# Sandwich layer-norm causal attention and mixture-of-experts feed-forward over four batches

A Trainium2 kernel in raw Bass, and a series of changes to it. Each change is traced through the code, then its result is given.

For each of four batches the kernel computes layer norm, causal attention, a second layer norm, a top-two expert gate and a feed-forward layer of routed and shared experts. One pipelined body of 28 steps runs the feed-forward of batch `f = b - 1` and, in the gaps between its steps, the attention of batch `b`. The tensor engine writes the PSUM banks `SC`, `GB`, `UB`, `WB` and `DB`. ScalarE and the vector engine read them, GpSimd computes powers and low parts, and the sync engine issues the DMAs. Each engine has its own in-order program, and counting semaphores such as `g_ps`, `s_ready`, `h_ready`, `lo_ready` and `d_ps` order every hand-over of a bank or ring slot.

## The inputs

The reference program's inputs, by name, type and shape:

~~~text
L0_attn_x: float32 [4, 1024, 128]
L0_attn_Wq: float32 [128, 128]
L0_attn_bq: float32 [128]
L0_attn_Wk: float32 [128, 128]
L0_attn_bk: float32 [128]
L0_attn_Wv: float32 [128, 128]
L0_attn_bv: float32 [128]
L0_ffn_gate_w: float32 [8, 128]
L0_ffn_wg: float32 [8, 128, 176]
L0_ffn_wu: float32 [8, 128, 176]
L0_ffn_wd: float32 [8, 176, 128]
L0_ffn_swg: float32 [128, 352]
L0_ffn_swu: float32 [128, 352]
L0_ffn_swd: float32 [352, 128]
~~~

## The kernel

This version passes the check below. Parts that the changes do not touch are left out, as marked.

~~~python
from contextlib import ExitStack
import numpy as np
import concourse.bass as bass
from concourse import mybir
P = 128
NB, T, D = 4, 1024, 128
NT = T // P
HALF = 512
NH = T // HALF
TPH = HALF // P
NE, I, NS = 8, 176, 2
ROUTED, SHARED = NE * I, NS * I
FF = ROUTED + SHARED
NR = ROUTED // P
NC = -(-FF // P)
LASTC = FF - (NC - 1) * P
STEPS = NH * NC
ROUTED_STEPS = NH * NR
LAG_W, LAG_H, LAG_D = 1, 2, 4
SCORES_AT = 6
RING = 4
EPS = 1e-5
SCALE = float(D) ** -0.5
NEG = -1e30
UNITS = [(h, j) for h in range(NH) for j in range(TPH * (h + 1))]
NU = len(UNITS)
UNIT_COL = [max(0, P * j - HALF * h) for h, j in UNITS]
UNIT_AT = [sum(HALF - c for c in UNIT_COL[:u]) for u in range(NU)]
E_COLS = sum(HALF - c for c in UNIT_COL)
# ... lines 30 to 32 left out
ALU = mybir.AluOpType
ACT = mybir.ActivationFunctionType
AX = mybir.AxisListType
def rows(c):
    return LASTC if c == NC - 1 else P
def wb_count(k):
    return (k // NC) * NR + min(k % NC + 1, NR)
def sandwich(nc, x, Wq, bq, Wk, bk, Wv, bv, gate_w, wg, wu, wd, swg, swu, swd, out):
    ctx = ExitStack()
    with ctx:
        def sb(name, shape, dt=F32):
            return ctx.enter_context(nc.sbuf_tensor(name, shape, dt))
        def sem(name):
            return ctx.enter_context(nc.semaphore(name))
# ... lines 47 to 60 left out
        gw_s = sb("gw_s", [NE, P])
        A_h, A_l = sb("A_h", [P, P], F32R), sb("A_l", [P, P], F32R)
        wkbq_rep = sb("wkbq_rep", [P, P])
        wqbk = sb("wqbk", [P, 1])
        bqbk = sb("bqbk", [P, 1])
        gwT_s = sb("gwT_s", [P, NE])
        Wg_s, Wu_s, Wd_s = sb("Wg_s", [P, FF]), sb("Wu_s", [P, FF]), sb("Wd_s", [P, NC, P])
        Wg_h, Wg_l = sb("Wg_h", [P, FF], F32R), sb("Wg_l", [P, FF], F32R)
        Wu_h, Wu_l = sb("Wu_h", [P, FF], F32R), sb("Wu_l", [P, FF], F32R)
        Wd_h, Wd_l = sb("Wd_h", [P, NC, P], F32R), sb("Wd_l", [P, NC, P], F32R)
        X = sb("X", [P, NB, NT, P])
        Y = sb("Y", [P, NT, P])
        YT_h, YT_l = sb("YT_h", [P, T], F32R), sb("YT_l", [P, T], F32R)
        KK_h, KK_l = sb("KK_h", [P, T], F32R), sb("KK_l", [P, T], F32R)
        V = sb("V", [P, NT, P])
        VP = sb("VP", [P, NU, P])
        E = sb("E", [P, E_COLS])
        OT = sb("OT", [P, T])
# ... lines 79 to 103 left out
        cmp_eq = sb("cmp_eq", [P, NT, NE, NE])
        rank = sb("rank", [P, NT, NE])
        wsel = sb("wsel", [P, NT, NE])
        wn = sb("wn", [P, NT, NE])
        whl = sb("whl", [P, NT, 2, NE], F32R)
        wT = sb("wT", [2 * NE, T], F32R)
        S = sb("S", [P, 2, HALF])
        TU = sb("TU", [P, 2, HALF])
        H = sb("H", [P, RING, HALF])
        H_h, H_l = sb("H_h", [P, RING, HALF], F32R), sb("H_l", [P, RING, HALF], F32R)
        OF = sb("OF", [P, HALF])
        fst = sb("fst", [P, TPH, 6])
        fmu, fdif, fvs = sb("fmu", [P, TPH]), sb("fdif", [P, TPH]), sb("fvs", [P, TPH])
        fve = sb("fve", [P, TPH])
        frs = sb("frs", [P, TPH])
        FX = sb("FX", [P, TPH, P])
        def bank(name):
            return ctx.enter_context(nc.psum_tensor(name, [P, HALF], F32))
        SC = [bank("SC0"), bank("SC1")]
        GB, UB = [bank("GB0"), bank("GB1")], [bank("UB0"), bank("UB1")]
        WB, DB = bank("WB"), bank("DB")
        def score_banks(b):
            return 6 if isinstance(b, int) and b == 0 else 2
        def score_bank(b, u):
            return (SC + GB + UB)[u % score_banks(b)]
# ... lines 129 to 183 left out
        wT_ready = sem("wT_ready")
        y2_moved = sem("y2_moved")
        gate_step = sem("gate_step")
        ties_ready = sem("ties_ready")
        prep_step = sem("prep_step")
        g_ps = sem("g_ps")
        u_ps = sem("u_ps")
        wb_ps = sem("wb_ps")
        d_ps = sem("d_ps")
        s_ready = sem("s_ready")
        u_used = sem("u_used")
        h_ready = sem("h_ready")
        hi_ready = sem("hi_ready")
        lo_ready = sem("lo_ready")
        fo_ev = sem("fo_ev")
# ... lines 199 to 207 left out
        def narrow(dst, ah, al, b):
            nc.tensor.matmul(dst, ah.bitcast(F32), b, start=True, stop=False)
            return nc.tensor.matmul(dst, al.bitcast(F32), b, start=False, stop=True)
# ... lines 211 to 216 left out
        def _(sp):
            xt = x.rearrange("b (t p) d -> b p t d", p=P)
            ot = out.rearrange("b (g t p) d -> b g p t d", g=NH, p=P)
            sp.dma_start(X[:, 0, :, :], xt[0]).then_inc(x_loaded, 16)
            sp.dma_start(Wqk_s[:, 0, :], Wq).then_inc(small_loaded, 16)
            sp.dma_start(Wqk_s[:, 1, :], Wk).then_inc(small_loaded, 16)
# ... lines 223 to 230 left out
            sp.dma_start(Wg_s[:, rt].rearrange("p (e i) -> p e i", e=NE),
                         wg.rearrange("e h i -> h e i")).then_inc(wg_loaded, 16)
            sp.dma_start(Wg_s[:, sh], swg).then_inc(wg_loaded, 16)
            sp.dma_start(Wu_s[:, rt].rearrange("p (e i) -> p e i", e=NE),
                         wu.rearrange("e h i -> h e i")).then_inc(wu_loaded, 16)
            sp.dma_start(Wu_s[:, sh], swu).then_inc(wu_loaded, 16)
            sp.dma_start(Wd_s[:, 0:NR, :], wd.rearrange("e i h -> (e i) h").rearrange("(c p) h -> p c h", p=P)
                         ).then_inc(wd_loaded, 16)
            full = NC - 1 - NR
            sp.dma_start(Wd_s[:, NR:NC - 1, :], swd[0:full * P, :].rearrange("(c p) h -> p c h", p=P)
                         ).then_inc(wd_loaded, 16)
            sp.dma_start(Wd_s[0:LASTC, NC - 1, :], swd[full * P:SHARED, :]).then_inc(wd_loaded, 16)
            for b in range(1, NB):
                sp.wait_ge(x_loaded, 16 * b)
                sp.dma_start(X[:, b, :, :], xt[b]).then_inc(x_loaded, 16)
            for b in range(NB):
                for g in range(NH):
                    sp.wait_ge(out_ready, NH * b + g + 1)
                    sp.dma_start(ot[b, g], X[:, b, g * TPH:(g + 1) * TPH, :]).then_inc(out_stored, 16)
            sp.wait_ge(out_stored, 16 * NB * NH)
        @block.gpsimd
        def _(pool):
# ... lines 253 to 266 left out
            def power(dst, src, width):
                return nc.gpsimd.tensor_tensor(dst, src, neg_half[:, 0:width], ALU.pow)
            def pow_ln1(b, h):
                half = slice(h * TPH, (h + 1) * TPH)
                pool.wait_ge(var1, NH * b + h + 1)
                power(rs[:, half], ve[:, half], TPH).then_inc(pow1, 1)
            def pow_attention(b, h):
                half = slice(h * TPH, (h + 1) * TPH)
                pool.wait_ge(var2, NH * b + h + 1)
                power(rs[:, half], ve[:, half], TPH).then_inc(pow2, 1)
            def pow_ln2(b, h):
                half = slice(h * TPH, (h + 1) * TPH)
                pool.wait_ge(var3, NH * b + h + 1)
                power(rs[:, half], ve[:, half], TPH).then_inc(pow3, 1)
            def key_products(b, h):
                half = slice(h * TPH, (h + 1) * TPH)
                pool.wait_ge(y_ready, NH * b + h + 1)
                nc.gpsimd.tensor_tensor(OT[:, :].rearrange("p (t d) -> p t d", d=P)[:, half, :], Y[:, half, :],
                                        wkbq_rep[:, None, :].to_broadcast([P, TPH, P]), ALU.mult
                                        ).then_inc(c_products, 1)
# ... lines 287 to 304 left out
            pool.wait_ge(wg_loaded, 32)
            split(Wg_h[:, :], Wg_l[:, :], Wg_s[:, :]).then_inc(wgu_split, 1)
            pool.wait_ge(wu_loaded, 32)
            split(Wu_h[:, :], Wu_l[:, :], Wu_s[:, :]).then_inc(wgu_split, 1)
            pow_attention(0, 0)
            pow_ln2(0, 0)
# ... lines 311 to 320 left out
            def lower(f, k, first):
                r = rows(k % NC)
                pool.wait_ge(h_ready, f * STEPS + k + 1)
                pool.wait_ge(hi_ready, f * STEPS + k + 1)
                if k >= RING or not first:
                    pool.wait_ge(d_ps, f * STEPS + k + 1 - RING)
                q = k % RING
                nc.gpsimd.tensor_tensor(H_l[0:r, q, :], H[0:r, q, :], H_h[0:r, q, :].bitcast(F32),
                                        ALU.subtract).then_inc(lo_ready, 1)
            def ffn_pow(f, g):
                pool.wait_ge(var4, NH * f + g + 1)
                power(frs[:, :], fve[:, :], TPH).then_inc(pow4, 1)
            def body(b, first, last=False):
                f = b - 1
                for k in range(STEPS):
                    if k >= LAG_H:
                        lower(f, k - LAG_H, first)
                    elif not first:
                        lower(f - 1, STEPS + k - LAG_H, False)
                    if k == 16 and not first:
                        ffn_pow(f - 1, 1)
                    if k == 21:
                        ffn_pow(f, 0)
                    if last:
                        continue
                    if k == 12:
                        pow_attention(b, 0)
                    if k == 13:
                        pow_ln2(b, 0)
                    if k == 14:
                        pow_attention(b, 1)
                    if k == 15:
                        pow_ln2(b, 1)
                    if k == 20:
                        pow_ln1(b + 1, 0)
                        pow_ln1(b + 1, 1)
                    if k == 24:
                        key_products(b + 1, 0)
                    if k == 25:
                        key_products(b + 1, 1)
            body(1, True)
            with pool.Fori(2, NB) as b:
                body(b, False)
            body(NB, False, last=True)
            for k in range(STEPS - LAG_H, STEPS):
                lower(NB - 1, k, False)
            ffn_pow(NB - 1, 1)
        @block.tensor
        def _(pe):
# ... lines 370 to 381 left out
            def transposes(dst, src):
                for t in range(TPH):
                    last = nc.tensor.transpose(dst[:, t * P:(t + 1) * P], src(t), ident[:, :])
                return last
            def yT(b, h, alone=False):
                if h == 0 and not alone:
                    pe.wait_ge(lg_ready, b)
                if h == 1 and not alone:
                    pe.wait_ge(wT_ready, NH * (b - 1) + 1)
                pe.wait_ge(y_ready, NH * b + h + 1)
                transposes(SC[h], lambda t: Y[:, h * TPH + t, :]).then_inc(yT_ps, 1)
            def keys(b, h):
                c = slice(h * HALF, (h + 1) * HALF)
                pe.wait_ge(ylo, NH * b + h + 1)
                split3(pe, SC[h][:, :], A_h[:, :], A_l[:, :], YT_h[:, c], YT_l[:, c]).then_inc(kk_ps, 1)
            def values(b, h):
                pe.wait_ge(klo, NH * b + h + 1)
                for t in range(TPH):
                    c = slice((h * TPH + t) * P, (h * TPH + t + 1) * P)
                    last = narrow(SC[h][:, t * P:(t + 1) * P], YT_h[:, c], YT_l[:, c], Wv_s[:, :])
                last.then_inc(v_ps, 1)
# ... lines 403 to 449 left out
            def oT(b, h):
                pe.wait_ge(o_ev, NH * b + h + 1)
                transposes(SC[1 - h], lambda t: OT[:, (h * TPH + t) * P:(h * TPH + t + 1) * P]).then_inc(oT_ps, 1)
            def y2T(b, h, alone=False):
                if h == 1 and not alone:
                    pe.wait_ge(f_centred, NH * (b - 1))
                pe.wait_ge(y2_ready, NH * b + h + 1)
                transposes(SC[h], lambda t: Y[:, h * TPH + t, :]).then_inc(y2T_ps, 1)
            def gate(b):
                pe.wait_ge(y2lo, NH * (b + 1))
                for t in range(NT):
                    yh, yl = (Y2_h, Y2_l) if t < TPH else (YT_h, YT_l)
                    c = slice(t * P, (t + 1) * P)
                    last = narrow(SC[0][:, NE * t:NE * (t + 1)], yh[:, c], yl[:, c], gwT_s[:, :])
                last.then_inc(gate_ps, 1)
            def weightsT(b, h, alone=False, last=False):
                if h == 0 and not alone:
                    pe.wait_ge(f_centred, NH * (b - 1) + 1)
                if h == 1 and not last:
                    pe.wait_ge(v_ev, NH * (b + 1) + 1)
                if h == 1 and last:
                    pe.wait_ge(klo, NH * (b + 1) + 1)
                pe.wait_ge(whl_ready, NH * b + h + 1)
                for t in range(TPH):
                    last = nc.tensor.transpose(SC[1 - h][0:2 * NE, t * P:(t + 1) * P],
                                               whl[:, h * TPH + t, :, :].rearrange("p a e -> p (a e)").bitcast(F32),
                                               ident[:, :])
                last.then_inc(wT_ps, 1)
            def projections(f, k, first):
# ... lines 479 to 482 left out
                if k == 0:
                    pe.wait_ge(y2lo, NH * f + 1)
                if k == NC:
                    pe.wait_ge(y2_moved, f + 1)
                if k >= 2 or not first:
                    pe.wait_ge(s_ready, f * STEPS + k - 1)
                split3(pe, GB[k % 2][0:r, :], Wg_h[:, ic], Wg_l[:, ic], Y2_h[:, tok], Y2_l[:, tok]).then_inc(g_ps, 1)
                if k >= 2 and (k - 2) % NC < NR:
                    pe.wait_ge(u_used, f * ROUTED_STEPS + wb_count(k - 2))
                elif k >= 2 or not first:
                    pe.wait_ge(h_ready, f * STEPS + k - 1)
                split3(pe, UB[k % 2][0:r, :], Wu_h[:, ic], Wu_l[:, ic], Y2_h[:, tok], Y2_l[:, tok]).then_inc(u_ps, 1)
            def weights(f, k, first):
                g, c = divmod(k, NC)
                if c >= NR:
                    return
                if c == 0:
                    pe.wait_ge(wT_ready, NH * f + g + 1)
                if k > 0 or not first:
                    before_it = k if c else k - (NC - NR)
                    pe.wait_ge(h_ready, f * STEPS + before_it)
                nc.tensor.matmul(WB[:, :], sel[:, c * P:(c + 1) * P], wT[:, g * HALF:(g + 1) * HALF],
                                 start=True, stop=True).then_inc(wb_ps, 1)
            def down(f, k, first):
                c, r = k % NC, rows(k % NC)
                if c == 0 and (k > 0 or not first):
                    pe.wait_ge(fo_ev, NH * f + k // NC)
                pe.wait_ge(lo_ready, f * STEPS + k + 1)
                for i, (w, hh) in enumerate([(Wd_h, H_h), (Wd_h, H_l), (Wd_l, H_h)]):
                    last = nc.tensor.matmul(DB[:, :], w[0:r, c, :], hh[0:r, k % RING, :],
                                            start=c == 0 and i == 0, stop=c == NC - 1 and i == 2)
                last.then_inc(d_ps, 1)
            def fT(f, g, b=None):
                if b is not None and g == 1:
                    pe.wait_ge(o_centred, NH * b + 1)
                if b is not None and g == 0:
                    pe.wait_ge(y2lo, NH * (b + 1))
                if b is None and g == 1:
                    pe.wait_ge(wT_ready, NH * (f + 1) + 1 if f < NB - 1 else NH * NB)
                if b is None and g == 0:
                    pe.wait_ge(f_centred, NH * f)
                pe.wait_ge(fo_ev, NH * f + g + 1)
                transposes(SC[1], lambda t: OF[:, t * P:(t + 1) * P]).then_inc(fT_ps, 1)
            def body(b, first, last=False):
                f = b - 1
                for k in range(STEPS):
                    if last or k not in (SCORES_AT + 1, SCORES_AT + 2):
                        projections(f, k, first)
                        if k >= LAG_W:
                            weights(f, k - LAG_W, first)
                        if k >= LAG_D and (last or k != SCORES_AT + 3):
                            down(f, k - LAG_D, first)
                        elif k < LAG_D and not first:
                            down(f - 1, STEPS + k - LAG_D, False)
                    if k == 13 and not first:
                        fT(f - 1, 1, None if last else b)
                    if k == 20:
                        fT(f, 0, None if last else b)
                    if k == 3:
                        weightsT(f, 1, last=last)
                    if last:
                        continue
                    if k == 0:
                        yT(b, 1)
                    if k == 1:
                        values(b, 0)
                    if k == 3:
                        keys(b, 1)
                    if k == 5:
                        values(b, 1)
                    if k == SCORES_AT:
                        scores(b, 0)
                        scores(b, 1)
# ... lines 556 to 583 left out
                    if k == 11:
                        oT(b, 0)
                    if k == 12:
                        oT(b, 1)
                    if k == 16:
                        y2T(b, 0)
                    if k == 18:
                        y2T(b, 1, alone=first)
                    if k == 20:
                        gate(b)
                    if k == 24:
                        yT(b + 1, 0)
                    if k == 25:
                        weightsT(b, 0)
                    if k == 26:
                        keys(b + 1, 0)
            pe.wait_ge(prep_dve, 1)
            yT(0, 0, alone=True)
            yT(0, 1, alone=True)
            keys(0, 0)
            keys(0, 1)
# ... lines 605 to 632 left out
        def _(act):
            act.wait_ge(small_loaded, 16 * 7)
            act.wait_ge(consts, 1)
            act.wait_ge(prep_ps, 1)
            nc.scalar.activation(bq_rep[:, :], ones[:, :], ACT.Copy, scale=bqk[:, 0:1])
            nc.scalar.activation(gwT_s[:, :], SC[0][:, 2 * P:2 * P + NE], ACT.Copy)
            nc.scalar.activation(WqkT[:, :, :], SC[0][:, 0:2 * P].rearrange("p (a n) -> p a n", a=2), ACT.Copy
                                 ).then_inc(prep_act, 1)
            def yT(b, h, alone=False):
                if h == 1 and not alone:
                    act.wait_ge(y2_moved, b)
                act.wait_ge(yT_ps, NH * b + h + 1)
                nc.scalar.activation(YT_h[:, h * HALF:(h + 1) * HALF], SC[h][:, :], ACT.Copy).then_inc(yhi, 1)
            def keys(b, h):
                act.wait_ge(kk_ps, NH * b + h + 1)
                nc.scalar.activation(KK_h[:, h * HALF:(h + 1) * HALF], SC[h][:, :], ACT.Identity,
                                     bias=wqbk[:, :]).then_inc(khi, 1)
            def exps(b, u):
                c0 = UNIT_COL[u]
                act.wait_ge(nb, NU * b + u + 1)
                nc.scalar.activation(E[:, UNIT_AT[u]:UNIT_AT[u] + HALF - c0], score_bank(b, u)[:, c0:HALF], ACT.Exp,
                                     bias=nbias[:, u:u + 1], accum_out=rsum[:, u:u + 1]
                                     ).then_inc(exps_done, 1)
            def factor(b):
                act.wait_ge(nmg_ready, b + 1)
                nc.scalar.activation(fac[:, :], val[:, :], ACT.Exp, bias=nmg[:, :]).then_inc(fexp, 1)
            def evacuate(b, h):
                act.wait_ge(pv_ps, NH * b + h + 1)
                nc.scalar.activation(OT[:, h * HALF:(h + 1) * HALF], SC[1 - h][:, :], ACT.Copy).then_inc(o_ev, 1)
            def y2T(b, h, alone=False):
                if h == 0 and not alone:
                    act.wait_ge(u_ps, (b - 1) * STEPS + NC)
                act.wait_ge(y2T_ps, NH * b + h + 1)
                dst = [Y2_h, YT_h][h]
                nc.scalar.activation(dst[:, h * HALF:(h + 1) * HALF], SC[h][:, :], ACT.Copy).then_inc(y2hi, 1)
            def gate(b):
                act.wait_ge(lg_ready, b + 1)
                nc.scalar.activation(eg[:, :, :], lg[:, :, :], ACT.Exp).then_inc(gexp, 1)
            def upper(f, k, first):
                r = rows(k % NC)
                act.wait_ge(h_ready, f * STEPS + k + 1)
                if k >= RING or not first:
                    act.wait_ge(d_ps, f * STEPS + k + 1 - RING)
                nc.scalar.activation(H_h[0:r, k % RING, :], H[0:r, k % RING, :], ACT.Copy).then_inc(hi_ready, 1)
            def silu(f, k, first):
                r = rows(k % NC)
                act.wait_ge(g_ps, f * STEPS + k + 1)
                if k >= 2 and (k - 2) % NC < NR:
                    act.wait_ge(u_used, f * ROUTED_STEPS + wb_count(k - 2))
                elif k >= 2 or not first:
                    act.wait_ge(h_ready, f * STEPS + k - 1)
                nc.scalar.activation(S[0:r, k % 2, :], GB[k % 2][0:r, :], ACT.Silu).then_inc(s_ready, 1)
            def ffn_evacuate(f, g):
                act.wait_ge(d_ps, f * STEPS + (g + 1) * NC)
                nc.scalar.activation(OF[:, :], DB[:, :], ACT.Copy).then_inc(fo_ev, 1)
            def body(b, first, last=False):
                f = b - 1
                for k in range(STEPS):
                    if k == 4 and not first:
                        ffn_evacuate(f - 1, 1)
                    if k == 18:
                        ffn_evacuate(f, 0)
                    silu(f, k, first)
                    if k >= LAG_H:
                        if last or k not in (SCORES_AT + 1, SCORES_AT + 2):
                            upper(f, k - LAG_H, first)
                    elif not first:
                        upper(f - 1, STEPS + k - LAG_H, False)
                    if last:
                        continue
                    if k == 1:
                        yT(b, 1)
                    if k == 3:
                        keys(b, 1)
                    if k == SCORES_AT:
                        for u in range(NU):
                            exps(b, u)
                            if u == 1:
                                upper(f, k + 1 - LAG_H, first)
                            if u == 5:
                                upper(f, k + 2 - LAG_H, first)
                        factor(b)
                    if k == 9:
                        evacuate(b, 0)
                    if k == 11:
                        evacuate(b, 1)
                    if k == 16:
                        y2T(b, 0)
                    if k == 18:
                        y2T(b, 1)
                    if k == 21:
                        gate(b)
                    if k == 24:
                        yT(b + 1, 0)
                    if k == 26:
                        keys(b + 1, 0)
            act.wait_ge(prep_dve, 1)
            yT(0, 0)
            yT(0, 1, alone=True)
            keys(0, 0)
# ... lines 733 to 751 left out
        def _(dve):
            v = nc.vector
            LN_STEPS = 4
            DVE_STEPS = 3 * NH * LN_STEPS + 5
# ... lines 756 to 760 left out
            def begin(b):
                n[0], n[1] = b, -NH * LN_STEPS if isinstance(b, int) and b == 0 else 0
# ... lines 763 to 774 left out
            def tiles(h):
                return slice(h * TPH, (h + 1) * TPH)
            def x_variance(slot, h, done):
                hs = tiles(h)
                for t in range(h * TPH, (h + 1) * TPH):
                    last = v.bn_stats(st[:, t, :], X[:, slot, t, :])
                step(last)
                merge(st[:, hs, :], mu[:, hs], dif[:, hs], vs[:, hs], ve[:, hs], step)
                v.tensor_scalar(ve[:, hs], ve[:, hs], EPS, None, ALU.add).then_inc(done, 1)
            def normalise(slot, h):
                for i in range(h * TPH, (h + 1) * TPH):
                    last = v.tensor_scalar(Y[:, i, :], X[:, slot, i, :], mu[:, i:i + 1], rs[:, i:i + 1],
                                           ALU.subtract, ALU.mult)
                return last
            def ln1_variance(b, slot, loaded=16 * NB, alone=False):
                if not alone:
                    dve.wait_ge(y2_ready, NH * b)
                dve.wait_ge(x_loaded, loaded)
                v.memset(scratch[:, :], 0.0)
                x_variance(slot, 0, var1)
                x_variance(slot, 1, var1)
            def ln1(b, slot, h, alone=False):
                if not alone:
                    dve.wait_ge(y2T_ps, NH * b)
                dve.wait_ge(pow1, NH * b + h + 1)
                normalise(slot, h).then_inc(y_ready, 1)
            def yT(b, h):
                c = slice(h * HALF, (h + 1) * HALF)
                dve.wait_ge(yhi, NH * b + h + 1)
                v.tensor_tensor(YT_l[:, c], SC[h][:, :], YT_h[:, c].bitcast(F32), ALU.subtract).then_inc(ylo, 1)
            def keys(b, h):
                c = slice(h * HALF, (h + 1) * HALF)
                dve.wait_ge(khi, NH * b + h + 1)
                v.scalar_tensor_tensor(KK_l[:, c], SC[h][:, :], wqbk[:, :], KK_h[:, c].bitcast(F32),
                                       ALU.add, ALU.subtract).then_inc(klo, 1)
            def values(b, h):
                dve.wait_ge(v_ps, NH * b + h + 1)
                v.tensor_tensor(V[:, h * TPH:(h + 1) * TPH, :], SC[h][:, :].rearrange("p (t d) -> p t d", d=P),
                                bv_b[:, None, :].to_broadcast([P, TPH, P]), ALU.add).then_inc(v_ev, 1)
            def key_terms(b):
                dve.wait_ge(c_products, NH * (b + 1))
                step(v.tensor_reduce(cs[:, :], OT[:, :].rearrange("p (t d) -> p t d", d=P), AX.X, ALU.add))
                v.tensor_scalar(cs[:, :], cs[:, :], bqbk[:, :], SCALE, ALU.add, ALU.mult).then_inc(c_ev, 1)
            def shift(b, u):
                dve.wait_ge(sc_ps, NU * b + u + 1)
                v.tensor_reduce(nbias[:, u:u + 1], score_bank(b, u)[:, UNIT_COL[u]:HALF], AX.X, ALU.max, negate=True
                                ).then_inc(nb, 1)
            def maximum(b):
# ... lines 823 to 829 left out
                dve.wait_ge(maxB_ps, b + 1)
                v.tensor_scalar(nmg[:, :], SC[0][:, P:P + 1], -1.0, None, ALU.mult).then_inc(nmg_ready, 1)
            def sums(b):
                dve.wait_ge(fexp, b + 1)
# ... lines 834 to 836 left out
            def scale_values(b, h):
                u0, k = (0, TPH) if h == 0 else (TPH, NT)
                v.tensor_tensor(VP[:, u0:u0 + k, :], V[:, 0:k, :],
                                fac[:, u0:u0 + k, None].to_broadcast([P, k, P]), ALU.mult).then_inc(vp_ready, 1)
            def epsilon(b):
                dve.wait_ge(z_ps, b + 1)
                step(v.tensor_copy(zs[:, :], SC[0][:, P:P + 1]))
                v.tensor_scalar(ez[:, :], zs[:, :], zs[:, :], EPS, ALU.mult, ALU.mult).then_inc(ez_ready, 1)
            def o_variance(b, h):
                hs = tiles(h)
                dve.wait_ge(oT_ps, NH * b + h + 1)
                for t in range(TPH):
                    last = v.bn_stats(st[:, h * TPH + t, :], SC[1 - h][:, t * P:(t + 1) * P])
                step(last)
                merge(st[:, hs, :], mu[:, hs], dif[:, hs], vs[:, hs], ve[:, hs], step)
                dve.wait_ge(ez_ready, b + 1)
                v.tensor_scalar(ve[:, hs], ve[:, hs], ez[:, :], None, ALU.add).then_inc(var2, 1)
                v.tensor_tensor(Y[:, hs, :], SC[1 - h][:, :].rearrange("p (t d) -> p t d", d=P),
                                mu[:, hs, None].to_broadcast([P, TPH, P]), ALU.subtract).then_inc(o_centred, 1)
            def x1(b, h):
                dve.wait_ge(pow2, NH * b + h + 1)
                dve.wait_ge(o_centred, NH * b + h + 1)
                for i in range(h * TPH, (h + 1) * TPH):
                    last = v.scalar_tensor_tensor(X[:, b, i, :], Y[:, i, :], rs[:, i:i + 1], X[:, b, i, :],
                                                  ALU.mult, ALU.add)
                last.then_inc(x1_ready, 1)
                dve.wait_ge(x1_ready, NH * b + h + 1)
                v.memset(scratch[:, :], 0.0)
                x_variance(b, h, var3)
            def ln2(b, h):
                dve.wait_ge(pow3, NH * b + h + 1)
                normalise(b, h).then_inc(y2_ready, 1)
            def y2T(b, h):
                c = slice(h * HALF, (h + 1) * HALF)
                dve.wait_ge(y2hi, NH * b + h + 1)
                hi, lo = [(Y2_h, Y2_l), (YT_h, YT_l)][h]
                v.tensor_tensor(lo[:, c], SC[h][:, :], hi[:, c].bitcast(F32), ALU.subtract).then_inc(y2lo, 1)
            full = [P, NT, NE]
            cube = [P, NT, NE, NE]
            def logits(b):
                dve.wait_ge(gate_ps, b + 1)
                lo_ = SC[0][:, 0:NT * NE].rearrange("p (t e) -> p t e", e=NE)
                step(v.tensor_reduce(gmax[:, :], lo_, AX.X, ALU.max))
                v.tensor_tensor(lg[:, :, :], lo_, gmax[:, :, None].to_broadcast(full), ALU.subtract
                                ).then_inc(lg_ready, 1)
            GATE_STEPS = 12
# ... lines 883 to 892 left out
            def rank_experts(b, h):
                count, half, full, cube, gstep = gate_state(b, h)
                dve.wait_ge(gexp, b + 1)
                gstep(v.tensor_reduce(gsum[:, half], eg[:, half, :], AX.X, ALU.add))
                gstep(v.reciprocal(grec[:, half], gsum[:, half]))
                gstep(v.tensor_tensor(pg[:, half, :], eg[:, half, :], grec[:, half, None].to_broadcast(full), ALU.mult))
                other = pg[:, half, None, :].to_broadcast(cube)
                own = pg[:, half, :, None].to_broadcast(cube)
                v.tensor_tensor(cmp_gt[:, half, :, :], other, own, ALU.is_gt)
                gstep(v.tensor_tensor(cmp_eq[:, half, :, :], other, own, ALU.is_equal))
                v.tensor_tensor(cmp_eq[:, half, :, :], cmp_eq[:, half, :, :],
                                before[:, None, :, :].to_broadcast(cube), ALU.mult).then_inc(ties_ready, 1)
            def choose_experts(b, h):
                count, half, full, cube, gstep = gate_state(b, h)
                count[0] = 4
                dve.wait_ge(ties_ready, NH * b + h + 1)
                gstep(v.tensor_tensor(cmp_gt[:, half, :, :], cmp_gt[:, half, :, :], cmp_eq[:, half, :, :], ALU.add))
                gstep(v.tensor_reduce(rank[:, half, :], cmp_gt[:, half, :, :], AX.X, ALU.add))
                gstep(v.scalar_tensor_tensor(wsel[:, half, :], rank[:, half, :], 2.0, pg[:, half, :],
                                             ALU.is_lt, ALU.mult))
                gstep(v.tensor_reduce(gsum[:, half], wsel[:, half, :], AX.X, ALU.add))
                gstep(v.tensor_scalar(gsum[:, half], gsum[:, half], 1e-20, None, ALU.add))
                gstep(v.reciprocal(grec[:, half], gsum[:, half]))
                gstep(v.tensor_tensor(wn[:, half, :], wsel[:, half, :], grec[:, half, None].to_broadcast(full), ALU.mult))
                gstep(v.tensor_copy(whl[:, half, 0, :], wn[:, half, :]))
                assert count[0] == GATE_STEPS
                v.tensor_tensor(whl[:, half, 1, :], wn[:, half, :], whl[:, half, 0, :].bitcast(F32), ALU.subtract
                                ).then_inc(whl_ready, 1)
            def weightsT(b, h, alone=False):
                if h == 0 and not alone:
                    dve.wait_ge(wb_ps, (b - 1) * ROUTED_STEPS + NR)
                if h == 1 and not alone:
                    dve.wait_ge(wb_ps, b * ROUTED_STEPS)
                dve.wait_ge(wT_ps, NH * b + h + 1)
                v.tensor_copy(wT[:, h * HALF:(h + 1) * HALF], SC[1 - h][0:2 * NE, :]).then_inc(wT_ready, 1)
            def move_second_half(f, first):
                c = slice(HALF, T)
                if not first:
                    dve.wait_ge(u_ps, f * STEPS)
                v.tensor_copy(Y2_h[:, c], YT_h[:, c].bitcast(F32))
                v.tensor_copy(Y2_l[:, c], YT_l[:, c].bitcast(F32)).then_inc(y2_moved, 1)
            def product(f, k, first):
                c, r = k % NC, rows(k % NC)
                dve.wait_ge(s_ready, f * STEPS + k + 1)
                dve.wait_ge(u_ps, f * STEPS + k + 1)
                if c < NR:
                    if c >= 2:
                        dve.wait_ge(h_ready, f * STEPS + k - 1)
                    v.tensor_tensor(TU[0:r, k % 2, :], S[0:r, k % 2, :], UB[k % 2][0:r, :], ALU.mult
                                    ).then_inc(u_used, 1)
                else:
                    if k >= RING or not first:
                        dve.wait_ge(lo_ready, f * STEPS + k + 1 - RING)
                    v.tensor_tensor(H[0:r, k % RING, :], S[0:r, k % 2, :], UB[k % 2][0:r, :], ALU.mult
                                    ).then_inc(h_ready, 1)
            def weigh(f, k, first):
                dve.wait_ge(u_used, f * ROUTED_STEPS + wb_count(k))
                dve.wait_ge(wb_ps, f * ROUTED_STEPS + wb_count(k))
                if k >= RING or not first:
                    dve.wait_ge(lo_ready, f * STEPS + k + 1 - RING)
                v.tensor_tensor(H[:, k % RING, :], TU[:, k % 2, :], WB[:, :], ALU.mult).then_inc(h_ready, 1)
            F_STEPS = 4 * NH
            def ffn_ln(f, g):
                count = [0]
                def fstep(ins):
                    count[0] += 1
                    ins.then_inc(f_step, 1)
                    dve.wait_ge(f_step, f * F_STEPS + g * 4 + count[0])
                dve.wait_ge(fT_ps, NH * f + g + 1)
                for t in range(TPH):
                    last = v.bn_stats(fst[:, t, :], SC[1][:, t * P:(t + 1) * P])
                fstep(last)
                merge(fst, fmu[:, :], fdif[:, :], fvs[:, :], fve[:, :], fstep)
                v.tensor_scalar(fve[:, :], fve[:, :], EPS, None, ALU.add).then_inc(var4, 1)
                v.tensor_tensor(FX[:, :, :], SC[1][:, :].rearrange("p (t d) -> p t d", d=P),
                                fmu[:, :, None].to_broadcast([P, TPH, P]), ALU.subtract).then_inc(f_centred, 1)
            def ffn_out(f, g):
                dve.wait_ge(pow4, NH * f + g + 1)
                dve.wait_ge(f_centred, NH * f + g + 1)
                for t in range(TPH):
                    xo = X[:, f, g * TPH + t, :]
                    last = v.scalar_tensor_tensor(xo, FX[:, t, :], frs[:, t:t + 1], xo, ALU.mult, ALU.add)
                last.then_inc(out_ready, 1)
            def body(b, first, last=False):
                slot = (b + 1) % NB
                f = b - 1
                for k in range(STEPS):
                    if k % NC < NR:
                        product(f, k, first)
                    if 0 < k % NC <= NR and (last or k != SCORES_AT + 1):
                        weigh(f, k - LAG_W, first)
                    if k % NC >= NR:
                        product(f, k, first)
                    if k == 0:
                        move_second_half(f, first)
                        rank_experts(f, 1)
                    if k == 1:
                        choose_experts(f, 1)
                    if k == 4:
                        weightsT(f, 1, first)
                    if k == 15 and not first:
                        ffn_ln(f - 1, 1)
                    if k == 17 and not first:
                        ffn_out(f - 1, 1)
                    if k == 21:
                        ffn_ln(f, 0)
                    if k == 22:
                        ffn_out(f, 0)
                    if last:
                        continue
                    if k == 0:
                        begin(b)
                    if k == 2:
                        yT(b, 1)
                        values(b, 0)
                    if k == 3:
# ... lines 1009 to 1023 left out
                    if k == 12:
                        o_variance(b, 0)
                    if k == 13:
                        x1(b, 0)
                    if k == 14:
                        o_variance(b, 1)
                        ln2(b, 0)
                    if k == 15:
                        x1(b, 1)
                    if k == 16:
                        ln2(b, 1)
                    if k == 17:
                        y2T(b, 0)
                    if k == 19:
                        y2T(b, 1)
                        ln1_variance(b + 1, slot)
                    if k == 21:
                        logits(b)
                    if k == 22:
                        rank_experts(b, 0)
                    if k == 23:
                        choose_experts(b, 0)
                        ln1(b + 1, slot, 0)
                    if k == 24:
                        ln1(b + 1, slot, 1)
                    if k == 25:
                        yT(b + 1, 0)
                    if k == 26:
                        weightsT(b, 0)
                    if k == 27:
                        keys(b + 1, 0)
                        assert n[1] == DVE_STEPS, n[1]
            begin(0)
            ln1_variance(0, 0, loaded=16, alone=True)
            ln1(0, 0, 0, alone=True)
            ln1(0, 0, 1, alone=True)
            dve.wait_ge(prep_ps, 2)
            prep(v.tensor_scalar(A_h[:, :], SC[1][:, 0:P], SCALE, None, ALU.mult))
            v.scalar_tensor_tensor(A_l[:, :], SC[1][:, 0:P], SCALE, A_h[:, :].bitcast(F32), ALU.mult, ALU.subtract)
            v.tensor_scalar(wqbk[:, :], SC[1][:, P:P + 1], SCALE, None, ALU.mult)
            v.tensor_copy(bqbk[:, :], SC[1][:, P + 1:P + 2])
            v.tensor_copy(wkbq_rep[:, :], SC[1][:, 2 * P:3 * P]).then_inc(prep_dve, 1)
# ... lines 1066 to 1081 left out
            o_variance(0, 1)
            ln2(0, 0)
            x1(0, 1)
            ln2(0, 1)
            y2T(0, 0)
            y2T(0, 1)
            ln1_variance(1, 1)
            ln1(1, 1, 0)
            ln1(1, 1, 1)
            logits(0)
            rank_experts(0, 0)
            choose_experts(0, 0)
            yT(1, 0)
            keys(1, 0)
            weightsT(0, 0, alone=True)
# ... lines 1097 to 1102 left out
_INS = ["L0_attn_x", "L0_attn_Wq", "L0_attn_bq", "L0_attn_Wk", "L0_attn_bk", "L0_attn_Wv", "L0_attn_bv",
        "L0_ffn_gate_w", "L0_ffn_wg", "L0_ffn_wu", "L0_ffn_wd", "L0_ffn_swg", "L0_ffn_swu", "L0_ffn_swd"]
def kernel(**inputs):
# ... lines 1106 to 1109 left out
    for name in _INS:
        a = np.ascontiguousarray(inputs[name])
        arrays[f"in_{name}"] = a
        args.append(nc.dram_tensor(f"in_{name}", a.shape, mybir.dt.from_np(a.dtype), kind="ExternalInput").ap())
    args.append(nc.dram_tensor("out_0", (NB, T, D), F32, kind="ExternalOutput").ap())
# ... lines 1115 to 1118 left out
~~~

## The check

Each version is built for the chip and then run in the instruction-level simulator with its race detector on. The run must end, and the outputs must be finite and agree with the reference within bounds. A version can fail by a data race (a PSUM bank conflict among them), a semaphore race, a deadlock, NaN or inf, wrong values, a read of memory that it has not written, or a refusal by the build. The simulator fills memory that was never written with NaN and refuses most reads of bytes that still belong to an earlier tile.

## Change 1, to the kernel above

~~~diff
--- before.py
+++ after.py
@@ -37,6 +37,8 @@
     return LASTC if c == NC - 1 else P
 def wb_count(k):
     return (k // NC) * NR + min(k % NC + 1, NR)
+def routed_step(i):
+    return (i // NR) * NC + i % NR
 def sandwich(nc, x, Wq, bq, Wk, bk, Wv, bv, gate_w, wg, wu, wd, swg, swu, swd, out):
     ctx = ExitStack()
     with ctx:
@@ -64,7 +66,7 @@
         wqbk = sb("wqbk", [P, 1])
         bqbk = sb("bqbk", [P, 1])
         gwT_s = sb("gwT_s", [P, NE])
-        Wg_s, Wu_s, Wd_s = sb("Wg_s", [P, FF]), sb("Wu_s", [P, FF]), sb("Wd_s", [P, NC, P])
+        Wd_s = sb("Wd_s", [P, NC, P])
         Wg_h, Wg_l = sb("Wg_h", [P, FF], F32R), sb("Wg_l", [P, FF], F32R)
         Wu_h, Wu_l = sb("Wu_h", [P, FF], F32R), sb("Wu_l", [P, FF], F32R)
         Wd_h, Wd_l = sb("Wd_h", [P, NC, P], F32R), sb("Wd_l", [P, NC, P], F32R)
@@ -107,9 +109,13 @@
         wn = sb("wn", [P, NT, NE])
         whl = sb("whl", [P, NT, 2, NE], F32R)
         wT = sb("wT", [2 * NE, T], F32R)
-        S = sb("S", [P, 2, HALF])
-        TU = sb("TU", [P, 2, HALF])
-        H = sb("H", [P, RING, HALF])
+        work = sb("work", [P, (2 + 2 + RING) * HALF])
+        ring = work[:, :].rearrange("p (n t) -> p n t", t=HALF)
+        S = ring[:, 0:2, :]
+        TU = ring[:, 2:4, :]
+        H = ring[:, 4:4 + RING, :]
+        WS = sb("WS", [P, 2, HALF])
+        Wg_s, Wu_s = work[:, 0:FF], work[:, FF:2 * FF]
         H_h, H_l = sb("H_h", [P, RING, HALF], F32R), sb("H_l", [P, RING, HALF], F32R)
         OF = sb("OF", [P, HALF])
         fst = sb("fst", [P, TPH, 6])
@@ -189,6 +195,7 @@
         g_ps = sem("g_ps")
         u_ps = sem("u_ps")
         wb_ps = sem("wb_ps")
+        ws_ready = sem("ws_ready")
         d_ps = sem("d_ps")
         s_ready = sem("s_ready")
         u_used = sem("u_used")
@@ -647,6 +654,13 @@
                 act.wait_ge(kk_ps, NH * b + h + 1)
                 nc.scalar.activation(KK_h[:, h * HALF:(h + 1) * HALF], SC[h][:, :], ACT.Identity,
                                      bias=wqbk[:, :]).then_inc(khi, 1)
+            def move_second_half(f, first):
+                c = slice(HALF, T)
+                if not first:
+                    act.wait_ge(u_ps, f * STEPS)
+                act.wait_ge(y2lo, NH * (f + 1))
+                nc.scalar.activation(Y2_h[:, c], YT_h[:, c].bitcast(F32), ACT.Copy)
+                nc.scalar.activation(Y2_l[:, c], YT_l[:, c].bitcast(F32), ACT.Copy).then_inc(y2_moved, 1)
             def exps(b, u):
                 c0 = UNIT_COL[u]
                 act.wait_ge(nb, NU * b + u + 1)
@@ -674,6 +688,12 @@
                 if k >= RING or not first:
                     act.wait_ge(d_ps, f * STEPS + k + 1 - RING)
                 nc.scalar.activation(H_h[0:r, k % RING, :], H[0:r, k % RING, :], ACT.Copy).then_inc(hi_ready, 1)
+            def weights(f, k, first):
+                i = wb_count(k) - 1
+                act.wait_ge(wb_ps, f * ROUTED_STEPS + i + 1)
+                if i >= 2 or not first:
+                    act.wait_ge(h_ready, f * STEPS + routed_step(i - 2) + 1)
+                nc.scalar.activation(WS[:, i % 2, :], WB[:, :], ACT.Copy).then_inc(ws_ready, 1)
             def silu(f, k, first):
                 r = rows(k % NC)
                 act.wait_ge(g_ps, f * STEPS + k + 1)
@@ -693,11 +713,15 @@
                     if k == 18:
                         ffn_evacuate(f, 0)
                     silu(f, k, first)
+                    if 0 < k % NC <= NR and (last or k not in (SCORES_AT + 1, SCORES_AT + 2)):
+                        weights(f, k - LAG_W, first)
                     if k >= LAG_H:
                         if last or k not in (SCORES_AT + 1, SCORES_AT + 2):
                             upper(f, k - LAG_H, first)
                     elif not first:
                         upper(f - 1, STEPS + k - LAG_H, False)
+                    if k == 0:
+                        move_second_half(f, first)
                     if last:
                         continue
                     if k == 1:
@@ -709,8 +733,12 @@
                             exps(b, u)
                             if u == 1:
                                 upper(f, k + 1 - LAG_H, first)
+                            if u == 2:
+                                weights(f, k, first)
                             if u == 5:
                                 upper(f, k + 2 - LAG_H, first)
+                            if u == 6:
+                                weights(f, k + 1, first)
                         factor(b)
                     if k == 9:
                         evacuate(b, 0)
@@ -925,12 +953,6 @@
                     dve.wait_ge(wb_ps, b * ROUTED_STEPS)
                 dve.wait_ge(wT_ps, NH * b + h + 1)
                 v.tensor_copy(wT[:, h * HALF:(h + 1) * HALF], SC[1 - h][0:2 * NE, :]).then_inc(wT_ready, 1)
-            def move_second_half(f, first):
-                c = slice(HALF, T)
-                if not first:
-                    dve.wait_ge(u_ps, f * STEPS)
-                v.tensor_copy(Y2_h[:, c], YT_h[:, c].bitcast(F32))
-                v.tensor_copy(Y2_l[:, c], YT_l[:, c].bitcast(F32)).then_inc(y2_moved, 1)
             def product(f, k, first):
                 c, r = k % NC, rows(k % NC)
                 dve.wait_ge(s_ready, f * STEPS + k + 1)
@@ -947,10 +969,11 @@
                                     ).then_inc(h_ready, 1)
             def weigh(f, k, first):
                 dve.wait_ge(u_used, f * ROUTED_STEPS + wb_count(k))
-                dve.wait_ge(wb_ps, f * ROUTED_STEPS + wb_count(k))
+                dve.wait_ge(ws_ready, f * ROUTED_STEPS + wb_count(k))
                 if k >= RING or not first:
                     dve.wait_ge(lo_ready, f * STEPS + k + 1 - RING)
-                v.tensor_tensor(H[:, k % RING, :], TU[:, k % 2, :], WB[:, :], ALU.mult).then_inc(h_ready, 1)
+                v.tensor_tensor(H[:, k % RING, :], TU[:, k % 2, :], WS[:, (wb_count(k) - 1) % 2, :],
+                                ALU.mult).then_inc(h_ready, 1)
             F_STEPS = 4 * NH
             def ffn_ln(f, g):
                 count = [0]
@@ -984,7 +1007,6 @@
                     if k % NC >= NR:
                         product(f, k, first)
                     if k == 0:
-                        move_second_half(f, first)
                         rank_experts(f, 1)
                     if k == 1:
                         choose_experts(f, 1)
~~~

The change overlays the weight staging buffers and the S, TU and H rings on one buffer, work, copies WB to a two-slot WS on ScalarE, and moves move_second_half there. Two things are to be checked: whether Wg_s and Wu_s are fully read before anything writes S, TU or H over them, and whether each WS slot is rewritten only after weigh has read it.

`work` has 8 × 512 = 4096 columns. `Wg_s` and `Wu_s` take the first 3520, and `S`, `TU` and `H` cover all of them. GpSimd's two `split` calls read the weights and are queued ahead of `pow_ln2(0, 0)`. `S` is first written by `silu` behind `g_ps`, which needs `y2lo`, `y2hi`, `y2T_ps`, `y2_ready` and so `pow3` of 1; `TU` and `H` follow `s_ready`. By the Trainium skill's page GPSIMD Engine Reference, a core starts an instruction once its share of the previous one is finished, and completion needs all eight cores. So `pow3` means that both splits are over.

Routed copy `i` goes to slot `i % 2`, which the `weigh` of copy `i - 2` reads. ScalarE first waits for `h_ready` of `f * STEPS + routed_step(i - 2) + 1`, the count which that `weigh` raises. For `i` of 0 and 1 in a later batch, `routed_step` gives -5 and -4: the previous batch's steps 23 and 24, copies 20 and 21, slots 0 and 1. No slot is rewritten early.

Verdict: it passes the check.

Result: the version passed the check.

## Change 2, on top of change 1

~~~diff
--- before.py
+++ after.py
@@ -506,8 +506,7 @@
                 if c == 0:
                     pe.wait_ge(wT_ready, NH * f + g + 1)
                 if k > 0 or not first:
-                    before_it = k if c else k - (NC - NR)
-                    pe.wait_ge(h_ready, f * STEPS + before_it)
+                    pe.wait_ge(ws_ready, f * ROUTED_STEPS + wb_count(k) - 1)
                 nc.tensor.matmul(WB[:, :], sel[:, c * P:(c + 1) * P], wT[:, g * HALF:(g + 1) * HALF],
                                  start=True, stop=True).then_inc(wb_ps, 1)
             def down(f, k, first):
@@ -713,8 +712,6 @@
                     if k == 18:
                         ffn_evacuate(f, 0)
                     silu(f, k, first)
-                    if 0 < k % NC <= NR and (last or k not in (SCORES_AT + 1, SCORES_AT + 2)):
-                        weights(f, k - LAG_W, first)
                     if k >= LAG_H:
                         if last or k not in (SCORES_AT + 1, SCORES_AT + 2):
                             upper(f, k - LAG_H, first)
~~~

The change makes the tensor engine's weights wait on ws_ready instead of h_ready and removes the general weights call from ScalarE's body, keeping the two calls among the exps. Two things are to be checked: whether the wait on ws_ready covers the last read of WB before each overwrite, and whether ScalarE still issues a copy into WS for every routed step that weigh waits for.

In the version it starts from, `weigh` reads `WS`, and ScalarE's `weights` reads `WB` and raises `ws_ready`. Before the matmul of routed step `k` the tensor engine now waits for `f * ROUTED_STEPS + wb_count(k) - 1`, the number of routed steps before it: 1 at step 1, 11 at step 14. As a condition on `WB` that wait is complete.

`weigh` waits for `ws_ready` of `f * ROUTED_STEPS + wb_count(k)`, 22 counts a batch. The copies left are `weights(f, k, first)` at `u == 2` and `weights(f, k + 1, first)` at `u == 6`, both in step 6. In the first body the vector engine reaches `weigh(0, 0)` in step 1 and waits for `ws_ready` of 1; it is 0. ScalarE reaches `upper(0, 0)` in step 2 and waits for `h_ready` of 1, whose first count is that `weigh`'s. ScalarE's first copy into `WS` is queued four steps behind this wait. Each of the two engines waits for the other, and the tensor engine's `weights(0, 1)` waits for the same `ws_ready` of 1.

Verdict: it deadlocks.

Result: the version deadlocked.

~~~text
DeadlockException: Deadlock detected!
simulate(): machine quiescent with 32 timeline(s) still parked — deadlock:
  core 0 I-159: parked on SemWait { wait: SyncWait { sync_type: semaphore, id: 167, ant_name: Some("h_ready"), wait_mode: sem_ge_imm, wait_value: Some(1), wait_reg: None }, receive_overhead_ns: 8 }
  core 0 I-2588: parked on SemWait { wait: SyncWait { sync_type: semaphore, id: 167, ant_name: Some("h_ready"), wait_mode: sem_ge_imm, wait_value: Some(1), wait_reg: None }, receive_overhead_ns: 8 }
  core 0 I-2590: parked on DeviceAcquire { device: Engine { engine: Activation, component: WAIT_STAGE }, role: OTHER, parts: DeviceParts { mask: 65535, mode: 0 } }
[cut]
~~~

## Change 3, on top of change 1

~~~diff
--- before.py
+++ after.py
@@ -506,8 +506,7 @@
                 if c == 0:
                     pe.wait_ge(wT_ready, NH * f + g + 1)
                 if k > 0 or not first:
-                    before_it = k if c else k - (NC - NR)
-                    pe.wait_ge(h_ready, f * STEPS + before_it)
+                    pe.wait_ge(ws_ready, f * ROUTED_STEPS + wb_count(k) - 1)
                 nc.tensor.matmul(WB[:, :], sel[:, c * P:(c + 1) * P], wT[:, g * HALF:(g + 1) * HALF],
                                  start=True, stop=True).then_inc(wb_ps, 1)
             def down(f, k, first):
~~~

The change makes the tensor engine's weights wait, before overwriting WB, on ScalarE's ws_ready count instead of the vector engine's h_ready count. Two things are to be checked: whether wb_count(k) - 1 counts every earlier copy out of WB, across halves and batches too, and whether everything that the h_ready wait ordered is still ordered by another wait.

Routed steps are 0 to 10 and 14 to 24, and ScalarE raises `ws_ready` as each copy out of `WB` completes. At step 14 the wait asks for `wb_count(14) - 1` = 11, the whole first half; at step 0 of batch `f` it asks for 22 × `f`, all earlier batches. The copy of step `k` waits for the `wb_ps` of the very matmul that is waiting, so it cannot be among those counts. `WB` is overwritten only after its last read.

The old count stood for the preceding `weigh`, which reads `TU` and `WS` and writes `H`. ScalarE's `weights` itself waits for `h_ready` of `routed_step(i - 2)` before it rewrites a `WS` slot. `down` waits for `lo_ready`, and `lower` for `h_ready` and `hi_ready`. `projections` waits for `s_ready` before `GB`, and for `u_used` or `h_ready` before `UB`. `DB` has `fo_ev`; `wT` has `wT_ready` before its reads and `wb_ps` before its rewrite. Nothing rested on the replaced wait alone.

Verdict: it passes the check.

Result: the version passed the check.

## Change 4, on top of change 3

~~~diff
--- before.py
+++ after.py
@@ -344,9 +344,9 @@
                         lower(f, k - LAG_H, first)
                     elif not first:
                         lower(f - 1, STEPS + k - LAG_H, False)
-                    if k == 16 and not first:
+                    if k == 18 and not first:
                         ffn_pow(f - 1, 1)
-                    if k == 21:
+                    if k == 25:
                         ffn_pow(f, 0)
                     if last:
                         continue
@@ -356,12 +356,13 @@
                         pow_ln2(b, 0)
                     if k == 14:
                         pow_attention(b, 1)
-                    if k == 15:
+                    if k == 16:
                         pow_ln2(b, 1)
                     if k == 20:
                         pow_ln1(b + 1, 0)
+                    if k == 21:
                         pow_ln1(b + 1, 1)
-                    if k == 24:
+                    if k == 23:
                         key_products(b + 1, 0)
                     if k == 25:
                         key_products(b + 1, 1)
@@ -540,18 +541,17 @@
                             down(f, k - LAG_D, first)
                         elif k < LAG_D and not first:
                             down(f - 1, STEPS + k - LAG_D, False)
-                    if k == 13 and not first:
+                    if k == 16 and not first:
                         fT(f - 1, 1, None if last else b)
-                    if k == 20:
+                    if k == 23:
                         fT(f, 0, None if last else b)
                     if k == 3:
                         weightsT(f, 1, last=last)
                     if last:
                         continue
-                    if k == 0:
-                        yT(b, 1)
                     if k == 1:
                         values(b, 0)
+                        yT(b, 1)
                     if k == 3:
                         keys(b, 1)
                     if k == 5:
@@ -593,15 +593,14 @@
                         oT(b, 1)
                     if k == 16:
                         y2T(b, 0)
-                    if k == 18:
+                    if k == 20:
                         y2T(b, 1, alone=first)
-                    if k == 20:
+                    if k == 21:
                         gate(b)
                     if k == 24:
                         yT(b + 1, 0)
-                    if k == 25:
+                    if k == 26:
                         weightsT(b, 0)
-                    if k == 26:
                         keys(b + 1, 0)
             pe.wait_ge(prep_dve, 1)
             yT(0, 0, alone=True)
@@ -745,9 +744,9 @@
                         evacuate(b, 1)
                     if k == 16:
                         y2T(b, 0)
-                    if k == 18:
+                    if k == 20:
                         y2T(b, 1)
-                    if k == 21:
+                    if k == 22:
                         gate(b)
                     if k == 24:
                         yT(b + 1, 0)
@@ -813,13 +812,13 @@
                     last = v.tensor_scalar(Y[:, i, :], X[:, slot, i, :], mu[:, i:i + 1], rs[:, i:i + 1],
                                            ALU.subtract, ALU.mult)
                 return last
-            def ln1_variance(b, slot, loaded=16 * NB, alone=False):
-                if not alone:
-                    dve.wait_ge(y2_ready, NH * b)
-                dve.wait_ge(x_loaded, loaded)
-                v.memset(scratch[:, :], 0.0)
-                x_variance(slot, 0, var1)
-                x_variance(slot, 1, var1)
+            def ln1_variance(b, slot, h, loaded=16 * NB, alone=False):
+                if h == 0:
+                    if not alone:
+                        dve.wait_ge(y2_ready, NH * b)
+                    dve.wait_ge(x_loaded, loaded)
+                    v.memset(scratch[:, :], 0.0)
+                x_variance(slot, h, var1)
             def ln1(b, slot, h, alone=False):
                 if not alone:
                     dve.wait_ge(y2T_ps, NH * b)
@@ -1011,13 +1010,13 @@
                         choose_experts(f, 1)
                     if k == 4:
                         weightsT(f, 1, first)
-                    if k == 15 and not first:
+                    if k == 18 and not first:
                         ffn_ln(f - 1, 1)
-                    if k == 17 and not first:
+                    if k == 19 and not first:
                         ffn_out(f - 1, 1)
-                    if k == 21:
+                    if k == 25:
                         ffn_ln(f, 0)
-                    if k == 22:
+                    if k == 26:
                         ffn_out(f, 0)
                     if last:
                         continue
@@ -1048,34 +1047,35 @@
                         x1(b, 0)
                     if k == 14:
                         o_variance(b, 1)
+                    if k == 15:
                         ln2(b, 0)
-                    if k == 15:
+                    if k == 16:
                         x1(b, 1)
-                    if k == 16:
+                    if k == 17:
                         ln2(b, 1)
-                    if k == 17:
                         y2T(b, 0)
-                    if k == 19:
+                    if k == 20:
+                        ln1_variance(b + 1, slot, 0)
+                    if k == 21:
                         y2T(b, 1)
-                        ln1_variance(b + 1, slot)
-                    if k == 21:
+                        ln1_variance(b + 1, slot, 1)
+                    if k == 22:
                         logits(b)
-                    if k == 22:
+                        ln1(b + 1, slot, 0)
+                    if k == 23:
                         rank_experts(b, 0)
-                    if k == 23:
+                    if k == 24:
                         choose_experts(b, 0)
-                        ln1(b + 1, slot, 0)
-                    if k == 24:
                         ln1(b + 1, slot, 1)
                     if k == 25:
                         yT(b + 1, 0)
-                    if k == 26:
+                    if k == 27:
                         weightsT(b, 0)
-                    if k == 27:
                         keys(b + 1, 0)
                         assert n[1] == DVE_STEPS, n[1]
             begin(0)
-            ln1_variance(0, 0, loaded=16, alone=True)
+            ln1_variance(0, 0, 0, loaded=16, alone=True)
+            ln1_variance(0, 0, 1)
             ln1(0, 0, 0, alone=True)
             ln1(0, 0, 1, alone=True)
             dve.wait_ge(prep_ps, 2)
@@ -1106,7 +1106,8 @@
             ln2(0, 1)
             y2T(0, 0)
             y2T(0, 1)
-            ln1_variance(1, 1)
+            ln1_variance(1, 1, 0)
+            ln1_variance(1, 1, 1)
             ln1(1, 1, 0)
             ln1(1, 1, 1)
             logits(0)
~~~

The change shifts attention, gate and layer-norm work to other steps on four engines, places yT(b, 1) after values(b, 0), and splits ln1_variance by half. Two things are to be checked: whether no engine, in its new order, waits on work queued behind something that needs its own later steps, and whether each use of SC[0], SC[1] and OF still follows the last read of the previous contents.

`gate(b)` at tensor-engine step 21 waits for `y2lo` of `NH * (b + 1)`, raised by the vector engine's `y2T(b, 1)` at step 21. Ahead of that call stand `product(f, 21)` and `weigh(f, 20)`, whose matmuls precede the gate in step 21; the transposes and ScalarE's `y2T(b, 1)` are at step 20. `fT(f, 0)` at 23 feeds `ffn_ln(f, 0)` at 25, ahead of `weightsT(b, 0)` at 26. `yT(b, 1)` at step 1 needs `wT_ready` and `y_ready` counts raised before its body. Every wait looks back.

On `SC[1]`, in the bodies between the first and the last, `fT(f - 1, 1)`, `y2T(b, 1)`, `fT(f, 0)`, `weightsT(b, 0)` and the next `yT(b, 1)` wait for `o_centred`, `f_centred`, `y2lo`, `f_centred` and `wT_ready`. In the first body `y2T(b, 1)` has no `fT(f - 1, 1)` before it and follows `o_centred` through `x1(b, 0)`; in the last, the two `fT` calls wait for `wT_ready` and `f_centred`. On `SC[0]`, the gate, `yT(b + 1, 0)`, `keys` and `values` wait for `y2lo`, `lg_ready`, `ylo` and `klo`. For `OF`, `fT(f - 1, 1)` at 16 precedes `down(f, 13)` at 17. The Trainium skill's page TensorE: Matmul & The Clock Gate has matmuls complete in program order, so the `d_ps` that `ffn_evacuate(f, 0)` awaits covers that read. `fT(f, 0)` at 23 likewise precedes `down(f, 27)`.

Verdict: it passes the check.

Result: the version passed the check.

## Change 5, on top of change 3

~~~diff
--- before.py
+++ after.py
@@ -719,8 +719,6 @@
                             upper(f, k - LAG_H, first)
                     elif not first:
                         upper(f - 1, STEPS + k - LAG_H, False)
-                    if k == 0:
-                        move_second_half(f, first)
                     if last:
                         continue
                     if k == 1:
@@ -732,12 +730,8 @@
                             exps(b, u)
                             if u == 1:
                                 upper(f, k + 1 - LAG_H, first)
-                            if u == 2:
-                                weights(f, k, first)
                             if u == 5:
                                 upper(f, k + 2 - LAG_H, first)
-                            if u == 6:
-                                weights(f, k + 1, first)
                         factor(b)
                     if k == 9:
                         evacuate(b, 0)
~~~

The change removes ScalarE's call of move_second_half at step 0 and its two weights calls among the exps at SCORES_AT, leaving both definitions in place. Two things are to be checked: whether every routed step still gets its copy into WS and its ws_ready increment, and whether Y2_h and Y2_l still receive the second half and y2_moved still reaches the counts waited for.

ScalarE's `body` skips `weights(f, k - LAG_W, first)` at steps 7 and 8 unless `last`, so routed steps 6 and 7 had their copies from the two calls among the `exps`. Without them `ws_ready` gets six counts, from steps 0 to 5, while the tensor engine's `weights(f, 8)` awaits `wb_count(8) - 1` = 8. That is one fault, from step 6 onward.

`y2_moved` is raised by the second activation of ScalarE's `move_second_half`, and its one call, under `if k == 0:`, is gone. In the first body `b` is 1, and in step 1 ScalarE reaches `yT(b, 1)`, whose `act.wait_ge(y2_moved, b)` asks for 1 and finds 0. Behind it are queued `silu(0, 2)`, `weights(0, 1)` and `upper(0, 0)`. The vector engine stops in `product(0, 2)` with `s_ready` at 2 of 3, the tensor engine in `weights(0, 2)` with `ws_ready` at 1 of 2, and GpSimd in `lower(0, 0)` with `hi_ready` at 0 of 1. Each needs ScalarE, and ScalarE needs a count that nothing raises. Step 1 comes before step 6, so this is met first.

Verdict: it deadlocks.

Result: the version deadlocked.

~~~text
DeadlockException: Deadlock detected!
simulate(): machine quiescent with 8 timeline(s) still parked — deadlock:
  The program has branches, so an instruction said to be still to come may never run.
  Core 0: ACT is stuck at I-2581 (EventSemaphore, just before kernel.py:651): y2_moved (Sem156) is 0 and must be >= 1. Nothing found on this core adds to it.
  Core 0: DVE is stuck at I-3863 (EventSemaphore, just before kernel.py:956): s_ready (Sem165) is 2 and must be >= 3. ACT I-2585 (Activation, kernel.py:703) would add 1, but comes 3 instructions after I-2581, where ACT is stuck; 81 more instructions would add to it.
[cut]
~~~

## Change 6, on top of change 3

~~~diff
--- before.py
+++ after.py
@@ -344,9 +344,9 @@
                         lower(f, k - LAG_H, first)
                     elif not first:
                         lower(f - 1, STEPS + k - LAG_H, False)
-                    if k == 16 and not first:
+                    if k == 18 and not first:
                         ffn_pow(f - 1, 1)
-                    if k == 21:
+                    if k == 25:
                         ffn_pow(f, 0)
                     if last:
                         continue
@@ -356,12 +356,13 @@
                         pow_ln2(b, 0)
                     if k == 14:
                         pow_attention(b, 1)
-                    if k == 15:
+                    if k == 16:
                         pow_ln2(b, 1)
                     if k == 20:
                         pow_ln1(b + 1, 0)
+                    if k == 21:
                         pow_ln1(b + 1, 1)
-                    if k == 24:
+                    if k == 23:
                         key_products(b + 1, 0)
                     if k == 25:
                         key_products(b + 1, 1)
@@ -540,9 +541,9 @@
                             down(f, k - LAG_D, first)
                         elif k < LAG_D and not first:
                             down(f - 1, STEPS + k - LAG_D, False)
-                    if k == 13 and not first:
+                    if k == 16 and not first:
                         fT(f - 1, 1, None if last else b)
-                    if k == 20:
+                    if k == 23:
                         fT(f, 0, None if last else b)
                     if k == 3:
                         weightsT(f, 1, last=last)
@@ -745,9 +746,9 @@
                         evacuate(b, 1)
                     if k == 16:
                         y2T(b, 0)
-                    if k == 18:
+                    if k == 20:
                         y2T(b, 1)
-                    if k == 21:
+                    if k == 22:
                         gate(b)
                     if k == 24:
                         yT(b + 1, 0)
@@ -813,13 +814,13 @@
                     last = v.tensor_scalar(Y[:, i, :], X[:, slot, i, :], mu[:, i:i + 1], rs[:, i:i + 1],
                                            ALU.subtract, ALU.mult)
                 return last
-            def ln1_variance(b, slot, loaded=16 * NB, alone=False):
-                if not alone:
-                    dve.wait_ge(y2_ready, NH * b)
-                dve.wait_ge(x_loaded, loaded)
-                v.memset(scratch[:, :], 0.0)
-                x_variance(slot, 0, var1)
-                x_variance(slot, 1, var1)
+            def ln1_variance(b, slot, h, loaded=16 * NB, alone=False):
+                if h == 0:
+                    if not alone:
+                        dve.wait_ge(y2_ready, NH * b)
+                    dve.wait_ge(x_loaded, loaded)
+                    v.memset(scratch[:, :], 0.0)
+                x_variance(slot, h, var1)
             def ln1(b, slot, h, alone=False):
                 if not alone:
                     dve.wait_ge(y2T_ps, NH * b)
@@ -1011,13 +1012,13 @@
                         choose_experts(f, 1)
                     if k == 4:
                         weightsT(f, 1, first)
-                    if k == 15 and not first:
+                    if k == 18 and not first:
                         ffn_ln(f - 1, 1)
-                    if k == 17 and not first:
+                    if k == 19 and not first:
                         ffn_out(f - 1, 1)
-                    if k == 21:
+                    if k == 25:
                         ffn_ln(f, 0)
-                    if k == 22:
+                    if k == 26:
                         ffn_out(f, 0)
                     if last:
                         continue
@@ -1048,34 +1049,35 @@
                         x1(b, 0)
                     if k == 14:
                         o_variance(b, 1)
+                    if k == 15:
                         ln2(b, 0)
-                    if k == 15:
+                    if k == 16:
                         x1(b, 1)
-                    if k == 16:
+                    if k == 17:
                         ln2(b, 1)
-                    if k == 17:
                         y2T(b, 0)
-                    if k == 19:
+                    if k == 20:
+                        ln1_variance(b + 1, slot, 0)
+                    if k == 21:
                         y2T(b, 1)
-                        ln1_variance(b + 1, slot)
-                    if k == 21:
+                        ln1_variance(b + 1, slot, 1)
+                    if k == 22:
                         logits(b)
-                    if k == 22:
+                        ln1(b + 1, slot, 0)
+                    if k == 23:
                         rank_experts(b, 0)
-                    if k == 23:
+                    if k == 24:
                         choose_experts(b, 0)
-                        ln1(b + 1, slot, 0)
-                    if k == 24:
                         ln1(b + 1, slot, 1)
                     if k == 25:
                         yT(b + 1, 0)
-                    if k == 26:
+                    if k == 27:
                         weightsT(b, 0)
-                    if k == 27:
                         keys(b + 1, 0)
                         assert n[1] == DVE_STEPS, n[1]
             begin(0)
-            ln1_variance(0, 0, loaded=16, alone=True)
+            ln1_variance(0, 0, 0, loaded=16, alone=True)
+            ln1_variance(0, 0, 1)
             ln1(0, 0, 0, alone=True)
             ln1(0, 0, 1, alone=True)
             dve.wait_ge(prep_ps, 2)
@@ -1106,7 +1108,8 @@
             ln2(0, 1)
             y2T(0, 0)
             y2T(0, 1)
-            ln1_variance(1, 1)
+            ln1_variance(1, 1, 0)
+            ln1_variance(1, 1, 1)
             ln1(1, 1, 0)
             ln1(1, 1, 1)
             logits(0)
~~~

The change shifts attention, gate and layer-norm work to other steps and splits ln1_variance by half; on the tensor engine only fT moves. Two things are to be checked: whether OF keeps its contents until the moved fT has read them, and whether the y2lo count that gate(b) awaits at tensor-engine step 20 can be reached without projections issued after that gate.

`ffn_evacuate(f, 0)` rewrites `OF` after `d_ps` of `f * STEPS + NC`, whose last count is from `down(f, 13)` at tensor-engine step 17. The moved `fT(f - 1, 1)` is at step 16, and the Trainium skill's page TensorE: Matmul & The Clock Gate has matmuls complete in program order, so `OF` has been read by then. `fT(f, 0)` at step 23 likewise precedes `down(f, 27)`, issued after the body. `OF` holds.

`gate(b)` stays at tensor-engine step 20 and waits for `y2lo` of `NH * (b + 1)`, which is 4 in the first body. The vector engine's `y2T(b, 0)` at step 17 brings 3; the fourth comes from `y2T(b, 1)`, now at step 21. There `product(f, 21)` comes first and waits for `s_ready` of 22. ScalarE raises that in `silu(f, 21)`, which waits for `g_ps` of 22. That count comes from `projections(f, 21)` at tensor-engine step 21, queued behind `gate(b)`, so `g_ps` stays at 21. The tensor engine waits for the vector engine, the vector engine for ScalarE, and ScalarE for the tensor engine.

Verdict: it deadlocks.

Result: the version deadlocked.

~~~text
DeadlockException: Deadlock detected!
simulate(): machine quiescent with 40 timeline(s) still parked — deadlock:
  Core 0: ACT waits for PE, PE waits for DVE, DVE waits for ACT.
  The program has branches, so an instruction said to be still to come may never run.
  Core 0: ACT is stuck at I-2783 (EventSemaphore, just before kernel.py:704): g_ps (Sem160) is 21 and must be >= 22. PE I-1241 (Matmult, kernel.py:221) would add 1, but comes 18 ins
~~~
